# Mixture-of-experts feed-forward and masked attention added to the input

A Trainium2 kernel in raw Bass, and a series of changes to it. Each change is traced through the code, then its result is given.

The first half normalises 2048 rows, routes each to two of eight experts, and scatters them into 128-row tiles in DRAM. SP streams expert weights in seven pieces through two halves of `raw`, and the Pool splits each piece into high and low parts in `whi` and `wlo`. The PE, ACT and DVE then run 39 tiles as a pipeline over eight PSUM banks and store the results in `y_d`. The second half loops over four batches: convolution, projections, attention and output matmuls on the PE, with ACT and DVE emptying the banks, while the Pool gathers expert rows and adds them to the residual. Inside each half, explicit semaphores with running counts order the hand-overs between engines.

## The inputs

The reference program's inputs, by name, type and shape:

~~~text
L0_attn_inputs: float32 [4, 512, 512]
L0_attn_conv_w: float32 [3, 512, 384]
L0_attn_conv_b: float32 [384]
L0_attn_wq: float32 [128, 16, 64]
L0_attn_bq: float32 [16, 64]
L0_attn_wk: float32 [128, 16, 64]
L0_attn_bk: float32 [16, 64]
L0_attn_wv: float32 [128, 16, 64]
L0_attn_bv: float32 [16, 64]
L0_attn_wo: float32 [16, 64, 128]
L0_attn_bo: float32 [128]
L0_attn_proj_w: float32 [128, 512]
L0_attn_proj_b: float32 [512]
L0_ffn_gate_w: float32 [8, 512]
L0_ffn_w1: float32 [8, 800, 512]
L0_ffn_w2: float32 [8, 512, 800]
L0_ffn_w3: float32 [8, 800, 512]
~~~

## The kernel

This version passes the check below. Parts that the changes do not touch are left out, as marked.

~~~python
import concourse.bass as bass
from concourse import mybir
from contextlib import ExitStack
F32 = mybir.dt.float32
F32R = mybir.dt.float32r
I32 = mybir.dt.int32
U32 = mybir.dt.uint32
ALU = mybir.AluOpType
ACT = mybir.ActivationFunctionType
AX = mybir.AxisListType.X
P = 128
BATCH, LEN, DM = 4, 512, 512
TOK = BATCH * LEN
NT = TOK // P
TPB = LEN // P
DC = DM // P
W, H, DH = 128, 16, 64
NE, FF, TOPK = 8, 800, 2
EPS = 1e-5
NEG = -1e9
BIG = 3e38
SCALE = DH ** -0.5
EXPERT_TILES = (TOPK * TOK + (P - 1) * NE) // P
LEAST_TILES = TOPK * TOK // P
SPARE = EXPERT_TILES - LEAST_TILES
SLOTS = EXPERT_TILES * P
NPAD = NE + SPARE
DUMP = SLOTS
FA, FB = 3 * P, FF - 3 * P
AC = (FF + P - 1) // P
FLAST = FF - (AC - 1) * P
PIECES = [(DC * FA, P), (DC * FA, P), (DC * FB, P), (DC * FB, P), (3 * DM, P), (3 * DM, P), (DM, FLAST)]
PIECE_AT = [sum(c for c, _ in PIECES[:i]) for i in range(len(PIECES))]
WCOLS = sum(c for c, _ in PIECES)
NPC = len(PIECES)
RAWW = max(c for c, _ in PIECES)
def build(nc, x, conv_w, columns, wq, wk, wv, bv, wo, proj_w, proj_b, gate, experts, out):
    xn_d = nc.dram_tensor("xn_rows", [TOK, DM], F32, kind="Internal").ap()
    xg_d = nc.dram_tensor("dispatched_rows", [SLOTS + NPAD * P, DM], F32, kind="Internal").ap()
    y_d = nc.dram_tensor("expert_rows", [SLOTS, DM], F32, kind="Internal").ap()
    ctx = ExitStack()
    with ctx:
        def keep(name, shape, dt=F32):
            return ctx.enter_context(nc.sbuf_tensor(name, shape, dt))
# ... lines 45 to 49 left out
        banks = [ctx.enter_context(nc.psum_tensor(f"bank{i}", [P, 512], F32)) for i in range(8)]
        experts_half(nc, t, banks, x, gate, experts, xn_d, xg_d, y_d)
        attention_half(nc, t, banks, x, xn_d, y_d, conv_w, columns, wq, wk, wv, bv, wo,
                       proj_w, proj_b, out)
def three_passes(nc, out, hi, lo, rhi, rlo, first=True, last=True):
    nc.tensor.matmul(out, hi, rhi, start=first, stop=False)
    nc.tensor.matmul(out, hi, rlo, start=False, stop=False)
    return nc.tensor.matmul(out, lo, rhi, start=False, stop=last)
def experts_half(nc, t, banks, x, gate, experts, xn_d, xg_d, y_d):
    ctx = ExitStack()
    with ctx:
        def sb(name, shape, dt=F32):
            return ctx.enter_context(nc.sbuf_tensor(name, shape, dt))
        def sem(name):
            return ctx.enter_context(nc.semaphore(name))
# ... lines 65 to 70 left out
        ysb = sb("ysb", [P, DM])
        tile_waits = sb("tile_waits", [1, EXPERT_TILES], I32)
        tile_slots = sb("tile_slots", [1, EXPERT_TILES], I32)
        released = sb("released", [1, NE], I32)
        slots_at = nc.sbuf_base
        whi, wlo = sb("whi", [P, 2 * WCOLS], F32R), sb("wlo", [P, 2 * WCOLS], F32R)
        at = {"whi": slots_at + 4 * WCOLS, "wlo": slots_at + 12 * WCOLS}
        def front(where, name, shape, dt=F32):
            size = 4
            for n in shape[1:]:
                size *= n
            h = nc.alloc_sbuf_tensor_at(name, shape, dt, offset=at[where])
            at[where] += (size + 31) // 32 * 32
            return h
        xb = front("wlo", "xb", [P, NT, DM])
        zrow = front("wlo", "zrow", [P, DM])
# ... lines 87 to 99 left out
        tails = front("whi", "tails", [P, SPARE])
        tileno = front("whi", "tileno", [1, EXPERT_TILES])
        prob = front("whi", "prob", [P, NT, NE])
        work = front("whi", "work", [P, NT, NE])
# ... lines 104 to 106 left out
        col = front("whi", "col", [P, 4, NT])
        picked = front("whi", "picked", [P, NE])
        need = front("whi", "need", [P, 6, NE])
        needi = front("whi", "needi", [P, NE], I32)
        padf = front("whi", "padf", [P, 3, NPAD])
        pads = front("whi", "pads", [P, NPAD], I32)
        cmp = front("whi", "cmp", [1, EXPERT_TILES, NE - 1])
        texp = front("whi", "texp", [1, EXPERT_TILES])
        texi = front("whi", "texi", [1, EXPERT_TILES], I32)
        assert at["whi"] <= slots_at + 8 * WCOLS and at["wlo"] <= slots_at + 16 * WCOLS
        hA1, hA3, hB1, hB3, tA, tB, tX, yP = banks
        logits, rank, total = tB, yP, hA1
        x_loaded = [sem(f"x_loaded{b}") for b in range(BATCH)]
        gate_loaded = sem("gate_loaded")
        consts = sem("consts")
        pool_turns, sp_turns = sem("pool_turns"), sem("sp_turns")
        dve_chain = sem("dve_chain")
        gate_split = sem("gate_split")
        var_ready, std_ready = sem("var_ready"), sem("std_ready")
        xn_ready = sem("xn_ready")
        xn_stored = sem("xn_stored")
        front_xT, front_hi, front_lo = sem("front_xT"), sem("front_hi"), sem("front_lo")
        logits_done = sem("logits_done")
        shifted, exp_done = sem("shifted"), sem("exp_done")
        picked_ready, rank_done = sem("picked_ready"), sem("rank_done")
        routed = sem("routed")
        sent, padded = sem("sent"), sem("padded")
# ... lines 134 to 139 left out
        aT_done, aT_hi, aT_lo = sem("aT_done"), sem("aT_hi"), sem("aT_lo")
        y_done, y_copied, y_stored = sem("y_done"), sem("y_copied"), sem("y_stored")
        block = ctx.enter_context(nc.Block())
        def piece(sb_tensor, slot_at, i):
            n, parts = PIECES[i]
            return sb_tensor[0:parts, bass.ds(slot_at + PIECE_AT[i], n)]
        @block.sync
        def _(sp):
            for b in range(BATCH):
                sp.dma_start(xb[:, TPB * b:TPB * (b + 1), :],
                             x[b * LEN:(b + 1) * LEN, :].rearrange("(j p) d -> p j d", p=P)).then_inc(x_loaded[b], 16)
                if b == 0:
                    sp.dma_start(gTf[:], gate).then_inc(gate_loaded, 16)
            def load(e, i, half, n):
                w, parts = PIECES[i]
                if n is not None:
                    sp.wait_ge(lo_split, n)
                    if not isinstance(n, int):
                        sp.sem_inc(sp_turns, 1)
                src = experts[bass.ds(e, 1), 0:parts, PIECE_AT[i]:PIECE_AT[i] + w].rearrange("a p w -> (a p) w")
                sp.dma_start(raw[0:parts, half, 0:w], src).then_inc(raw_loaded[half], 16)
            for i in range(NPC + 2):
                load(i // NPC, i % NPC, i % 2, i - 1 if i >= 2 else None)
            for b in range(BATCH):
                sp.wait_ge(xn_ready, TPB * (b + 1))
                sp.dma_start(xn_d[b * LEN:(b + 1) * LEN, :].rearrange("(j p) d -> p j d", p=P),
                             xb[:, TPB * b:TPB * (b + 1), :]).then_inc(xn_stored, 16)
            for i in range(NPC + 2, 2 * NPC):
                load(i // NPC, i % NPC, i % 2, i - 1)
            with sp.Fori(1, NE // 2) as k:
                for i in range(2 * NPC):
                    load(k * 2 + i // NPC, i % NPC, i % 2, k * (2 * NPC) + (i - 1))
            sp.wait_ge(xn_stored, 16 * BATCH)
        @block.gpsimd
        def _(pool):
            g = nc.gpsimd
            g.memset(ident[:], 0.0).then_inc(consts, 1)
            g.memset(less[:], 0.0).then_inc(consts, 1)
            g.memset(ones[:], 1.0).then_inc(consts, 1)
            g.memset(zrow[:], 0.0).then_inc(consts, 1)
            pool.wait_ge(consts, 2)
            g.affine_select(out=ident[:], in_=ident[:], compare_op=ALU.not_equal, fill=1.0, base=0,
                            pattern=[[-1, P]], channel_multiplier=1).then_inc(consts, 1)
            g.affine_select(out=less[:], in_=less[:], compare_op=ALU.is_ge, fill=1.0, base=0,
                            pattern=[[-1, P]], channel_multiplier=1).then_inc(consts, 1)
            ok = dict(allow_small_or_imprecise_dtypes=True)
            g.iota(lane[:], [[1, 1]], base=0, channel_multiplier=1, **ok).then_inc(consts, 1)
            g.iota(eno[:], [[1, NE]], base=-NE, channel_multiplier=0, **ok).then_inc(consts, 1)
            g.iota(dumps[:], [[P, NPAD]], base=DUMP, channel_multiplier=1, **ok).then_inc(consts, 1)
            g.iota(tails[:], [[P, SPARE]], base=0, channel_multiplier=1, **ok).then_inc(consts, 1)
            g.iota(tileno[:], [[1, EXPERT_TILES]], base=0, channel_multiplier=0, **ok).then_inc(consts, 1)
            def after(semaphore, count):
                pool.wait_ge(semaphore, count)
                pool.sem_inc(pool_turns, 1)
            def split(i, half, slot_at, loads, n):
                w, parts = PIECES[i]
                after(raw_loaded[half], loads)
                src = raw[0:parts, half, 0:w]
                hi, lo = piece(whi, slot_at, i), piece(wlo, slot_at, i)
                g.tensor_copy(hi, src).then_inc(hi_split, 1)
                pool.wait_ge(hi_split, n + 1)
                g.tensor_tensor(lo, src, hi.bitcast(F32), ALU.subtract).then_inc(lo_split, 1)
            for i in range(NPC):
                split(i, i % 2, 0, 16 * (i // 2 + 1), i)
            pool.wait_ge(routed, 1)
            for j in range(NPAD):
                g.indirect_dma_start(xg_d[:, :], bass.IndirectOffsetOnAxis(ap=pads[:, j:j + 1].bitcast(U32), axis=0),
                                     zrow[:], None).then_inc(padded, 16)
            for i in range(NT):
                for k in range(TOPK):
                    g.indirect_dma_start(xg_d[:, :],
                                         bass.IndirectOffsetOnAxis(ap=slot[:, k, i:i + 1].bitcast(U32), axis=0),
                                         xb[:, i, :], None).then_inc(sent, 16)
            pool.wait_ge(padded, 16 * NPAD)
            pool.wait_ge(sent, 16 * TOPK * NT)
            pool.wait_ge(xn_stored, 16 * BATCH)
            for i in range(NPC):
                n = NPC + i
                split(i, n % 2, WCOLS, 16 * (n // 2 + 1), n)
            with pool.Fori(1, NE // 2) as k:
                for e in range(2):
                    r = pool.value_load(released[0:1, bass.ds(k * 2 + e, 1)], min_val=0, max_val=EXPERT_TILES)
                    after(y_done, r)
                    for i in range(NPC):
                        n = e * NPC + i
                        split(i, n % 2, e * WCOLS, (k * NPC + (n // 2 + 1)) * 16, k * (2 * NPC) + n)
        @block.tensor
        def _(pe):
            mm = nc.tensor.matmul
            pe.wait_ge(consts, 6)
            def front_transpose(i):
                pe.wait_ge(xn_ready, i + 1)
                if i >= 2:
# ... lines 233 to 254 left out
            mm(rank[:, 0:NT * NE], ones[:], before[:], start=False, stop=True)
            mm(total[:, 0:NE], ones[:], picked[:], start=True, stop=True).then_inc(rank_done, 1)
            def transpose_rows(n):
                pe.wait_ge(row_loaded, n * 16)
                for c in range(DC):
                    last = nc.tensor.transpose(tX[:, c * P:(c + 1) * P], xrow[:, c * P:(c + 1) * P], ident[:])
                last.then_inc(xT_done, 1)
            def up(n, part, base, at):
                f = (FA, FB)[part]
                pe.wait_ge(lo_split, base + (2 * part + 2))
                for w in range(2):
                    bank = ((hA1, hA3), (hB1, hB3))[part][w]
                    for c in range(DC):
                        o = PIECE_AT[2 * part + w] + c * f
                        last = three_passes(nc, bank[:, 0:f], xTh[:, c, :], xTl[:, c, :],
                                            whi[:, bass.ds(at + o, f)], wlo[:, bass.ds(at + o, f)],
                                            c == 0, c == DC - 1)
                last.then_inc((hA_done, hB_done)[part], 1)
            def transpose_act(n):
                pe.wait_ge(actA, n)
                pe.wait_ge(actB, n)
                for c in range(AC):
                    m = min(P, FF - c * P)
                    bank = (tA, tB)[c // 3 if c < 6 else 1]
                    o = c * P if c < 3 else (c - 3) * P
                    last = nc.tensor.transpose(bank[0:m, o:o + P], act[:, c * P:c * P + m], ident[:])
                last.then_inc(aT_done, 1)
            def down(n, base, at):
                pe.wait_ge(lo_split, base + NPC)
                pe.wait_ge(aT_hi, n)
                pe.wait_ge(aT_lo, n)
                pe.wait_ge(y_copied, n - 1)
                for c in range(AC):
                    m = min(P, FF - c * P)
                    o = PIECE_AT[4] + c * DM
                    last = three_passes(nc, yP[:, :], aTh[0:m, c, :], aTl[0:m, c, :],
                                        whi[0:m, bass.ds(at + o, DM)], wlo[0:m, bass.ds(at + o, DM)],
                                        c == 0, c == AC - 1)
                last.then_inc(y_done, 1)
            def place(n):
                base = pe.value_load(tile_waits[0:1, bass.ds(n, 1)], min_val=0, max_val=(NE - 1) * NPC)
                at = pe.value_load(tile_slots[0:1, bass.ds(n, 1)], min_val=0, max_val=WCOLS)
                return base, at
            def tile(n, before=True, after=True):
                base, at = place(n)
                pe.wait_ge(xT_hi, n + 1)
                pe.wait_ge(xT_lo, n + 1)
                up(n, 0, base, at)
                if before:
                    transpose_act(n)
                up(n, 1, base, at)
                if after:
                    transpose_rows(n + 2)
                if before:
                    down(n, *place(n - 1))
            pe.wait_ge(routed, 1)
            transpose_rows(1)
            tile(0, before=False)
            with pe.Fori(1, EXPERT_TILES - 1) as n:
                tile(n)
            tile(EXPERT_TILES - 1, after=False)
            transpose_act(EXPERT_TILES)
            down(EXPERT_TILES, *place(EXPERT_TILES - 1))
        @block.scalar
        def _(a):
            s = nc.scalar
            a.wait_ge(var_ready, 1)
            s.activation(std[:], var[:], ACT.Sqrt).then_inc(std_ready, 1)
            for i in range(NT):
                a.wait_ge(front_xT, i + 1)
                if i >= 2:
                    a.wait_ge(logits_done, i - 1)
                h = (xTh[:], aTh[:, 0:DC, :])[i % 2]
                s.activation(h, (tX, tA)[i % 2][:].rearrange("p (c t) -> p c t", c=DC), ACT.Copy).then_inc(front_hi, 1)
            a.wait_ge(shifted, 1)
            s.activation(prob[:], work[:], ACT.Exp).then_inc(exp_done, 1)
            def load_rows(n):
                a.dma_start(xrow[:], xg_d[bass.ds(n * P, P), :]).then_inc(row_loaded, 16)
            def hi_xT(n):
                a.wait_ge(xT_done, n)
                s.activation(xTh[:], tX[:].rearrange("p (c t) -> p c t", c=DC), ACT.Copy).then_inc(xT_hi, 1)
            def hi_aT(n):
                a.wait_ge(aT_done, n)
                s.activation(aTh[:, 0:3, :], tA[:, 0:3 * P].rearrange("p (c t) -> p c t", c=3), ACT.Copy)
                s.activation(aTh[:, 3:6, :], tB[:, 0:3 * P].rearrange("p (c t) -> p c t", c=3), ACT.Copy)
                s.activation(aTh[0:FLAST, 6, :], tB[0:FLAST, 3 * P:4 * P], ACT.Copy).then_inc(aT_hi, 1)
            def gate_part(n, part):
                a.wait_ge((hA_done, hB_done)[part], n + 1)
                if not isinstance(n, int) or n:
                    a.wait_ge((actA, actB)[part], n)
                f0, f = (0, FA)[part], (FA, FB)[part]
                s.activation(silu[:, f0:f0 + f], (hA1, hB1)[part][:, 0:f], ACT.Silu).then_inc((siluA, siluB)[part], 1)
            def store_y(n):
                a.wait_ge(y_done, n)
                if not isinstance(n, int) or n > 1:
                    a.wait_ge(y_stored, (n - 1) * 16)
                s.activation(ysb[:], yP[:], ACT.Copy).then_inc(y_copied, 1)
                a.wait_ge(y_copied, n)
                a.dma_start(y_d[bass.ds((n - 1) * P, P), :], ysb[:]).then_inc(y_stored, 16)
            def tile(n, before=True, after=True, fetch=True):
                gate_part(n, 0)
                if before:
                    hi_aT(n)
                gate_part(n, 1)
                if after:
                    hi_xT(n + 2)
                    if fetch:
                        load_rows(n + 2)
                if before:
                    store_y(n)
            a.wait_ge(padded, 16 * NPAD)
            a.wait_ge(sent, 16 * TOPK * NT)
            load_rows(0)
            hi_xT(1)
            load_rows(1)
            tile(0, before=False)
            with a.Fori(1, EXPERT_TILES - 2) as n:
                tile(n)
            tile(EXPERT_TILES - 2, fetch=False)
            tile(EXPERT_TILES - 1, after=False)
            hi_aT(EXPERT_TILES)
            store_y(EXPERT_TILES)
            a.wait_ge(y_stored, EXPERT_TILES * 16)
        @block.vector
        def _(d):
            v = nc.vector
            links = [0]
            def link(ins):
                links[0] += 1
                ins.then_inc(dve_chain, 1)
                d.wait_ge(dve_chain, links[0])
            def over_experts(ap):
                return ap.unsqueeze(2).to_broadcast([P, NT, NE])
            def over_tiles(ap):
                return ap.unsqueeze(1).to_broadcast([P, NT, NE])
            d.wait_ge(gate_loaded, 16)
            v.tensor_copy(gTh[:], gTf[:]).then_inc(gate_split, 1)
# ... lines 392 to 409 left out
            def normalise(i):
                v.tensor_scalar(xb[:, i, :], xb[:, i, :], mv[:, i, 0:1], rstd[:, i:i + 1], ALU.subtract, ALU.mult)\
                    .then_inc(xn_ready, 1)
# ... lines 413 to 444 left out
            for i in range(1, NT):
                link(v.tensor_tensor(before[:, i, :], before[:, i - 1, :], work[:, i - 1, :], ALU.add))
            v.tensor_tensor(picked[:], before[:, NT - 1, :], work[:, NT - 1, :], ALU.add).then_inc(picked_ready, 1)
            d.wait_ge(rank_done, 1)
            rows, tiles, ends, starts, cond, spare = (need[:, i, :] for i in range(6))
# ... lines 450 to 476 left out
            v.tensor_copy(pads[:], use)
            link(v.tensor_tensor(cmp[:], ends[0:1, 0:NE - 1].unsqueeze(1).to_broadcast([1, EXPERT_TILES, NE - 1]),
                                 tileno[:].unsqueeze(2).to_broadcast([1, EXPERT_TILES, NE - 1]), ALU.is_le))
            link(v.tensor_reduce(texp[:], cmp[:], AX, ALU.add))
            v.tensor_scalar(tile_waits[:], texp[:], float(NPC), None, ALU.mult)
            link(v.tensor_copy(texi[:], texp[:]))
            link(v.tensor_single_scalar(texi[:], texi[:], 1, op=ALU.bitwise_and))
            v.tensor_scalar(tile_slots[:], texi[:], float(WCOLS), None, ALU.mult)
            link(v.memset(released[:], 0))
            v.tensor_copy(released[0:1, 2:NE], ends[0:1, 0:NE - 2]).then_inc(routed, 1)
            def up_part(n, part):
                d.wait_ge((siluA, siluB)[part], n + 1)
                d.wait_ge((hA_done, hB_done)[part], n + 1)
                if not isinstance(n, int) or n:
                    d.wait_ge(aT_done, n)
                f0, f = (0, FA)[part], (FA, FB)[part]
# ... lines 493 to 498 left out
            def lo_aT(n):
# ... lines 500 to 504 left out
                v.tensor_tensor(aTl[0:FLAST, 6, :], tB[0:FLAST, 3 * P:4 * P],
                                aTh[0:FLAST, 6, :].bitcast(F32), ALU.subtract).then_inc(aT_lo, 1)
            def tile(n, before=True, after=True):
                up_part(n, 0)
                if before:
                    lo_aT(n)
                up_part(n, 1)
                if after:
                    lo_xT(n + 2)
            lo_xT(1)
            tile(0, before=False)
            with d.Fori(1, EXPERT_TILES - 1) as n:
                tile(n)
            tile(EXPERT_TILES - 1, after=False)
            lo_aT(EXPERT_TILES)
def attention_half(nc, t, banks, x, xn_d, y_d, conv_w, columns, wq, wk, wv, bv, wo, proj_w, proj_b, out):
    ctx = ExitStack()
    with ctx:
        def sb(name, shape, dt=F32):
            return ctx.enter_context(nc.sbuf_tensor(name, shape, dt))
        def sem(name):
            return ctx.enter_context(nc.semaphore(name))
        ident, slot, gates = t["ident"], t["slot"], t["gates"]
        TAPS, PROJ = 3, 3
        NO = W * PROJ
        HP = H // 2
        GH = 8
        GP = GH // 2
        STEPS = TPB * H // GH
        LP = LEN + 2
# ... lines 535 to 539 left out
        pwf = qk[:].rearrange("p a b c -> p (a b c)")[:, TAPS * DC * NO:TAPS * DC * NO + PROJ * H * DH]\
            .rearrange("p (a b) -> p a b", b=H * DH)
        xs = sb("xs", [P, 2, DM])
        xTh, xTl = sb("axTh", [P, DC, LP], F32R), sb("axTl", [P, DC, LP], F32R)
        qkvh, qkvl = sb("qkvh", [P, PROJ, LEN], F32R), sb("qkvl", [P, PROJ, LEN], F32R)
# ... lines 545 to 549 left out
        o = sb("o", [P, 2, GH * DH])
        oT = sb("oT", [P, HP, LEN])
        att = sb("att", [P, LEN])
        res = sb("res", [P, 2, DM])
        ye = sb("ye", [P, TOPK, DM])
        idx, gate = sb("idx", [P, TOPK], I32), sb("gate", [P, TOPK])
        mask = sb("mask", [P, P])
        cols = sb("cols", [P, PROJ + 2 * HP + 1])
        cb, bqs, bks, bos = (cols[:, a:z] for a, z in ((0, PROJ), (PROJ, PROJ + HP), (PROJ + HP, PROJ + 2 * HP),
                                                       (PROJ + 2 * HP, PROJ + 2 * HP + 1)))
        bvb, pjb = sb("bvb", [P, H * DH]), sb("pjb", [P, DM])
        pool_turns, sp_turns = sem("a_pool_turns"), sem("a_sp_turns")
        weights_loaded, small_loaded = sem("weights_loaded"), sem("small_loaded")
        weights_hi, weights_lo = sem("weights_hi"), sem("weights_lo")
        bias_scaled, zeroed, masked_ready = sem("bias_scaled"), sem("zeroed"), sem("masked_ready")
        xs_loaded, xs_T = [sem("xs_loaded0"), sem("xs_loaded1")], sem("xs_T")
        x_hi, x_lo = sem("x_hi"), sem("x_lo")
        conv_done, conv_hi, conv_lo = sem("conv_done"), sem("conv_hi"), sem("conv_lo")
        proj_done, q_ready, kv_ready = sem("proj_done"), sem("q_ready"), sem("kv_ready")
        s_done, masked, maxed, p_ready = sem("s_done"), sem("masked"), sem("maxed"), sem("p_ready")
        pT_done, pT_ready, pv_done = sem("pT_done"), sem("pT_ready"), sem("pv_done")
        inv_ready = sem("inv_ready")
        o_ready, oT_done, oT_ready = sem("o_ready"), sem("oT_done"), sem("oT_ready")
        wo_done, att_ready, out_done, out_ready = sem("wo_done"), sem("att_ready"), sem("out_done"), sem("out_ready")
        picked, gathered = sem("picked_cols"), sem("gathered")
        out_stored, res_loaded = ([sem(f"{name}{i}") for i in range(2)] for name in ("out_stored", "res_loaded"))
        scaled, res_ready, pool_chain = sem("scaled"), sem("res_ready"), sem("res_parts")
        block = ctx.enter_context(nc.Block())
        def turn(b, n):
            return b * (TPB // 2) + (n // 2 + 1)
        def batches(eng, body):
            with eng.Fori(0, BATCH - 1) as b:
                body(b, True)
            body(BATCH - 1, False)
        @block.sync
        def _(sp):
            sp.dma_start(cwf, conv_w.rearrange("t (c p) o -> p (t c) o", p=P)).then_inc(weights_loaded, 16)
            for n, w in enumerate((wq, wk, wv)):
                sp.dma_start(pwf[:, n, :], w.rearrange("d h e -> d (h e)")).then_inc(weights_loaded, 16)
            for n in range(TPB):
                if n >= 2:
                    sp.wait_ge(xs_T, n - 1)
                sp.dma_start(xs[:, n % 2, :], xn_d[n * P:(n + 1) * P, :]).then_inc(xs_loaded[n % 2], 16)
            sp.dma_start(wo_s[:], wo.rearrange("h e w -> (h e) w").rearrange("(c p) w -> p c w", p=P)).then_inc(small_loaded, 16)
            sp.dma_start(pj_s[:], proj_w).then_inc(small_loaded, 16)
            def body(b, more):
                if more:
                    for n in range(TPB):
                        i = (b + 1) * TPB + n
                        sp.wait_ge(xs_T, i - 1)
                        sp.sem_inc(sp_turns, 1)
                        sp.dma_start(xs[:, n % 2, :], xn_d[bass.ds(i * P, P), :]).then_inc(xs_loaded[n % 2], 16)
                for n in range(TPB + 2):
                    if n < TPB:
                        i = b * TPB + n
                        if n >= 2:
                            sp.wait_ge(out_stored[n % 2], (turn(b, n) - 1) * 16)
                            sp.sem_inc(sp_turns, 1)
                        sp.dma_start(res[:, n % 2, :], x[bass.ds(i * P, P), :]).then_inc(res_loaded[n % 2], 16)
                    if 1 <= n <= TPB:
                        i = b * TPB + n - 1
                        sp.wait_ge(out_ready, i + 1)
                        sp.sem_inc(sp_turns, 1)
                        sp.dma_start(out[bass.ds(i * P, P), :], res[:, (n - 1) % 2, :]).then_inc(out_stored[(n - 1) % 2], 16)
                for buf in range(2):
                    sp.wait_ge(out_stored[buf], (b + 1) * (TPB // 2 * 16))
                    sp.sem_inc(sp_turns, 1)
            batches(sp, body)
        @block.gpsimd
        def _(pool):
            g = nc.gpsimd
            g.memset(mask[:], BIG).then_inc(masked_ready, 1)
            pool.wait_ge(masked_ready, 1)
            g.affine_select(out=mask[:], in_=mask[:], compare_op=ALU.is_ge, fill=NEG, base=0,
                            pattern=[[-1, P]], channel_multiplier=1).then_inc(masked_ready, 1)
            for z in (xTh, xTl):
                for col in (0, LP - 1):
                    g.memset(z[:, :, col:col + 1].bitcast(F32), 0.0).then_inc(zeroed, 1)
            pool.wait_ge(small_loaded, 16 * SMALL)
            def after(semaphore, count):
                pool.wait_ge(semaphore, count)
                pool.sem_inc(pool_turns, 1)
            def body(b, more):
                for n in range(TPB):
                    i = b * TPB + n
                    if not isinstance(i, int) or i:
                        after(res_ready, i)
                    g.tensor_copy(idx[:], slot[:, :, bass.ds(i, 1)].rearrange("p k a -> p (k a)")).then_inc(picked, 1)
                    g.tensor_copy(gate[:], gates[:, :, bass.ds(i, 1)].rearrange("p k a -> p (k a)")).then_inc(picked, 1)
                    after(picked, (i + 1) * 2)
                    for k in range(TOPK):
                        g.indirect_dma_start(ye[:, k, :], None, y_d[:, :],
                                             bass.IndirectOffsetOnAxis(ap=idx[:, k:k + 1].bitcast(U32), axis=0))\
                            .then_inc(gathered, 16)
                    r = res[:, n % 2, :]
                    pool.wait_ge(res_loaded[n % 2], turn(b, n) * 16)
                    g.tensor_tensor(r, r, pjb[:], ALU.add).then_inc(pool_chain, 1)
                    after(gathered, (i + 1) * (16 * TOPK))
                    for k in range(TOPK):
                        g.tensor_scalar(ye[:, k, :], ye[:, k, :], gate[:, k:k + 1], None, ALU.mult).then_inc(scaled, 1)
                    pool.wait_ge(scaled, (i + 1) * TOPK)
                    pool.wait_ge(pool_chain, i * 2 + 1)
                    g.tensor_tensor(r, r, ye[:, 0, :], ALU.add).then_inc(pool_chain, 1)
                    pool.wait_ge(pool_chain, i * 2 + 2)
                    g.tensor_tensor(r, r, ye[:, 1, :], ALU.add).then_inc(res_ready, 1)
            batches(pool, body)
        def conv_splits():
            for n in range(0, TAPS * DC, 3):
                yield cwh[:, n:n + 3, :], cwl[:, n:n + 3, :], cwf[:, n:n + 3, :]
            for n in range(PROJ):
                yield pwh[:, n, :], pwl[:, n, :], pwf[:, n, :]
        SPLITS = TAPS * DC // 3 + PROJ
        @block.tensor
        def _(pe):
            mm = nc.tensor.matmul
            def transpose_x(b, n):
                i = b * TPB + n
                pe.wait_ge(xs_loaded[n % 2], turn(b, n) * 16)
                if n >= 2:
                    pe.wait_ge(x_hi, i - 1)
                    pe.wait_ge(x_lo, i - 1)
                bank = banks[7 - n % 2]
                for c in range(DC):
                    last = nc.tensor.transpose(bank[:, c * P:(c + 1) * P], xs[:, n % 2, c * P:(c + 1) * P], ident[:])
                last.then_inc(xs_T, 1)
            for n in range(TPB):
                transpose_x(0, n)
            pe.wait_ge(zeroed, 4)
            pe.wait_ge(weights_lo, SPLITS)
            pe.wait_ge(small_loaded, 16 * SMALL)
            def body(b, more):
                pe.wait_ge(x_hi, (b + 1) * TPB)
                pe.wait_ge(x_lo, (b + 1) * TPB)
                if not isinstance(b, int) or b:
                    pe.wait_ge(out_ready, b * TPB)
                for n in range(PROJ):
                    for j in range(TAPS * DC):
                        tap, c = j // DC, j % DC
                        last = three_passes(nc, banks[n][:], cwh[:, j, n * W:(n + 1) * W], cwl[:, j, n * W:(n + 1) * W],
                                            xTh[:, c, tap:tap + LEN], xTl[:, c, tap:tap + LEN],
                                            j == 0, j == TAPS * DC - 1)
                    last.then_inc(conv_done, 1)
                if more:
                    for n in range(TPB):
                        transpose_x(b + 1, n)
                pe.wait_ge(conv_hi, (b + 1) * PROJ)
                pe.wait_ge(conv_lo, (b + 1) * PROJ)
                for r in range(2 * HP + 2 * TPB):
                    if r >= 4:
                        r4 = r - 4
                        if r4 < 2 * HP and r4 % 2 == 0:
                            pe.wait_ge(q_ready, b * HP + (r4 // 2 + 1))
                        elif r4 < 2 * HP:
                            pe.wait_ge(kv_ready, b * (HP + 2 * TPB) + (r4 // 2 + 1))
                        else:
                            pe.wait_ge(kv_ready, b * (HP + 2 * TPB) + (r4 - HP + 1))
# ... lines 706 to 757 left out
                    last.then_inc(pv_done, 1)
                    if g:
                        transpose_o(g - 1)
                transpose_o(STEPS - 1)
                pe.wait_ge(oT_ready, (b + 1) * STEPS)
                for c in range(HP):
                    last = mm(banks[7][:], wo_s[:, c, :], oT[:, c, :], start=c == 0, stop=c == HP - 1)
                last.then_inc(wo_done, 1)
                pe.wait_ge(att_ready, b + 1)
                for n in range(TPB):
                    mm(banks[n][:], att[:, n * P:(n + 1) * P], pj_s[:], start=True, stop=True).then_inc(out_done, 1)
            batches(pe, body)
        @block.scalar
        def _(a):
            sc = nc.scalar
            a.dma_start(cols[:], columns).then_inc(small_loaded, 16)
            a.dma_start(bvb[:], bv.rearrange("h e -> (h e)").rearrange("(n w) -> n w", n=1).to_broadcast([P, H * DH]))\
                .then_inc(small_loaded, 16)
            a.dma_start(pjb[:], proj_b.rearrange("(n w) -> n w", n=1).to_broadcast([P, DM])).then_inc(small_loaded, 16)
            a.wait_ge(weights_loaded, 16 * 4)
            for hi, _, src in conv_splits():
                sc.activation(hi, src, ACT.Copy).then_inc(weights_hi, 1)
            def hi_x(i, n):
                a.wait_ge(xs_T, i + 1)
                sc.activation(xTh[:, :, 1 + n * P:1 + (n + 1) * P], banks[7 - n % 2][:].rearrange("p (c t) -> p c t", c=DC),
                              ACT.Copy).then_inc(x_hi, 1)
            for n in range(TPB):
                hi_x(n, n)
            a.wait_ge(bias_scaled, 1)
            a.wait_ge(small_loaded, 16 * SMALL)
            def body(b, more):
                for n in range(PROJ):
                    a.wait_ge(conv_done, b * PROJ + (n + 1))
                    sc.activation(qkvh[:, n, :], banks[n][:], ACT.Identity, bias=cb[:, n:n + 1]).then_inc(conv_hi, 1)
                if more:
                    for n in range(TPB):
                        hi_x((b + 1) * TPB + n, n)
                NP = 2 * HP + 2 * TPB
                for c in range(HP):
                    a.wait_ge(proj_done, b * NP + (2 * c + 1))
                    sc.activation(qk[:, 0, c, :], banks[2 * c % 4][:], ACT.Identity, bias=bqs[:, c:c + 1], scale=SCALE)\
                        .then_inc(q_ready, 1)
                def exps(g):
                    a.wait_ge(maxed, b * STEPS + (g + 1))
                    for j in range(GH):
                        last = sc.activation(s[:, g % 2, j, :], s[:, g % 2, j, :], ACT.Exp, bias=nmax[:, g % 2, j:j + 1],
                                             accum_out=rsum[:, g % 4, j:j + 1])
                    last.then_inc(p_ready, 1)
                exps(0)
                for g in range(STEPS):
                    if g + 1 < STEPS:
                        exps(g + 1)
                    if g:
                        oT_copy(b, g - 1)
                oT_copy(b, STEPS - 1)
                a.wait_ge(wo_done, b + 1)
                sc.activation(att[:], banks[7][:], ACT.Identity, bias=bos).then_inc(att_ready, 1)
            def oT_copy(b, g):
                a.wait_ge(oT_done, b * STEPS + (g + 1))
                blk, hh = g // 2, g % 2
                sc.activation(oT[:, hh * GP:(hh + 1) * GP, blk * P:(blk + 1) * P],
                              banks[7][:].rearrange("p (c t) -> p c t", c=GP), ACT.Copy).then_inc(oT_ready, 1)
            batches(a, body)
        @block.vector
        def _(d):
# ... lines 823 to 836 left out
            def body(b, more):
                for n in range(PROJ):
                    d.wait_ge(conv_hi, b * PROJ + (n + 1))
                    v.scalar_tensor_tensor(qkvl[:, n, :], banks[n][:], cb[:, n:n + 1], qkvh[:, n, :].bitcast(F32),
                                           ALU.add, ALU.subtract).then_inc(conv_lo, 1)
                if more:
                    for n in range(TPB):
                        lo_x((b + 1) * TPB + n, n)
                NP = 2 * HP + 2 * TPB
                for c in range(HP):
                    d.wait_ge(proj_done, b * NP + (2 * c + 2))
                    v.tensor_scalar(qk[:, 1, c, :], banks[(2 * c + 1) % 4][:], bks[:, c:c + 1], None, ALU.add)\
                        .then_inc(kv_ready, 1)
                for r in range(2 * TPB):
                    d.wait_ge(proj_done, b * NP + (2 * HP + r + 1))
                    half = slice((r % 2) * 512, (r % 2) * 512 + 512)
                    v.tensor_tensor(vh[:, r // 2, half], banks[r % 4][:], bvb[:, half], ALU.add).then_inc(kv_ready, 1)
                def mask_max(g):
                    d.wait_ge(s_done, b * STEPS + (g + 1))
                    for half in range(2):
                        last = v.tensor_tensor(s[:, g % 2, half * GP:(half + 1) * GP, :],
                                               banks[2 * (g % 2) + half][:].rearrange("p (j k) -> p j k", j=GP),
                                               mask[:].unsqueeze(1).to_broadcast([P, GP, P]), ALU.min)
                    last.then_inc(masked, 1)
                    d.wait_ge(masked, b * STEPS + (g + 1))
                    v.tensor_reduce(nmax[:, g % 2, :], s[:, g % 2, :, :], AX, ALU.max, negate=True).then_inc(maxed, 1)
                mask_max(0)
                mask_max(1)
                for g in range(STEPS):
                    d.wait_ge(pT_done, b * STEPS + (g + 1))
                    for half in range(2):
                        last = v.tensor_copy(pT[:, half * GP:(half + 1) * GP, :],
                                             banks[4 + half][:].rearrange("p (j k) -> p j k", j=GP))
                    last.then_inc(pT_ready, 1)
                    v.reciprocal(rinv[:, g % 2, :], rsum[:, g % 4, :]).then_inc(inv_ready, 1)
                    if g + 2 < STEPS:
                        mask_max(g + 2)
                    d.wait_ge(pv_done, b * STEPS + (g + 1))
                    d.wait_ge(inv_ready, b * STEPS + (g + 1))
                    v.tensor_tensor(o[:, g % 2, :].rearrange("p (c a e) -> p c a e", a=2, e=DH),
                                    banks[6][:].rearrange("p (c a e) -> p c a e", a=2, e=DH),
                                    rinv[:, g % 2, :].rearrange("p (a c) -> p c a", a=2).unsqueeze(3)
                                    .to_broadcast([P, GP, 2, DH]), ALU.mult).then_inc(o_ready, 1)
                for n in range(TPB):
                    i = b * TPB + n
                    d.wait_ge(out_done, i + 1)
                    d.wait_ge(res_ready, i + 1)
                    v.tensor_tensor(res[:, n % 2, :], banks[n][:], res[:, n % 2, :], ALU.add).then_inc(out_ready, 1)
            batches(d, body)
SMALL = 5
_OUT = ((TOK, DM), "float32")
def kernel(**inputs):
    import numpy as _np
    import concourse.bacc as _bacc
    from concourse import mybir as _mybir
    from concourse.bass_utils import run_bass_kernel_spmd as _run
    g = {k.replace("L0_attn_", "").replace("L0_ffn_", "ffn_"): _np.asarray(v) for k, v in inputs.items()}
    def chunked(w, rows):
        e, r, c = w.shape
        return w.reshape(e, r // rows, rows, c).transpose(0, 2, 1, 3).reshape(e, rows, -1)
    w1, w3, w2 = (g[k].transpose(0, 2, 1) for k in ("ffn_w1", "ffn_w3", "ffn_w2"))
    last = _np.zeros((NE, P, DM), w2.dtype)
# ... lines 899 to 912 left out
    args = [nc.dram_tensor(f"in_{k}", v.shape, _mybir.dt.from_np(v.dtype), kind="ExternalInput").ap()
            for k, v in arrays.items()]
    out = nc.dram_tensor("out_0", _OUT[0], _mybir.dt.from_np(_np.dtype(_OUT[1])), kind="ExternalOutput").ap()
    build(nc, *args, out)
    r = _run(nc, [{f"in_{k}": v for k, v in arrays.items()}], core_ids=[0])
    return _np.asarray(r.results[0]["out_0"]).reshape(BATCH, LEN, DM)
~~~

## The check

Each version is built for the chip and then run in the instruction-level simulator with its race detector on. The run must end, and the outputs must be finite and agree with the reference within bounds. A version can fail by a data race (a PSUM bank conflict among them), a semaphore race, a deadlock, NaN or inf, wrong values, a read of memory that it has not written, or a refusal by the build. The simulator fills memory that was never written with NaN and refuses most reads of bytes that still belong to an earlier tile.

## Change 1, to the kernel above

This one passes the check and is taken as given; a later change starts from it.

~~~diff
--- before.py
+++ after.py
@@ -218,7 +218,7 @@
                 split(i, n % 2, WCOLS, 16 * (n // 2 + 1), n)
             with pool.Fori(1, NE // 2) as k:
                 for e in range(2):
-                    r = pool.value_load(released[0:1, bass.ds(k * 2 + e, 1)], min_val=0, max_val=EXPERT_TILES)
+                    r = pool.value_load(released[0:1, bass.ds(k * 2 + e, 1)], min_val=1, max_val=EXPERT_TILES)
                     after(y_done, r)
                     for i in range(NPC):
                         n = e * NPC + i
@@ -310,7 +310,8 @@
             pe.wait_ge(routed, 1)
             transpose_rows(1)
             tile(0, before=False)
-            with pe.Fori(1, EXPERT_TILES - 1) as n:
+            tile(1)
+            with pe.Fori(2, EXPERT_TILES - 1) as n:
                 tile(n)
             tile(EXPERT_TILES - 1, after=False)
             transpose_act(EXPERT_TILES)
@@ -368,7 +369,8 @@
             hi_xT(1)
             load_rows(1)
             tile(0, before=False)
-            with a.Fori(1, EXPERT_TILES - 2) as n:
+            tile(1)
+            with a.Fori(2, EXPERT_TILES - 2) as n:
                 tile(n)
             tile(EXPERT_TILES - 2, fetch=False)
             tile(EXPERT_TILES - 1, after=False)
@@ -632,8 +634,6 @@
             def body(b, more):
                 for n in range(TPB):
                     i = b * TPB + n
-                    if not isinstance(i, int) or i:
-                        after(res_ready, i)
                     g.tensor_copy(idx[:], slot[:, :, bass.ds(i, 1)].rearrange("p k a -> p (k a)")).then_inc(picked, 1)
                     g.tensor_copy(gate[:], gates[:, :, bass.ds(i, 1)].rearrange("p k a -> p (k a)")).then_inc(picked, 1)
                     after(picked, (i + 1) * 2)
@@ -652,6 +652,7 @@
                     g.tensor_tensor(r, r, ye[:, 0, :], ALU.add).then_inc(pool_chain, 1)
                     pool.wait_ge(pool_chain, i * 2 + 2)
                     g.tensor_tensor(r, r, ye[:, 1, :], ALU.add).then_inc(res_ready, 1)
+                    after(res_ready, i + 1)
             batches(pool, body)
         def conv_splits():
             for n in range(0, TAPS * DC, 3):
@@ -680,8 +681,6 @@
             def body(b, more):
                 pe.wait_ge(x_hi, (b + 1) * TPB)
                 pe.wait_ge(x_lo, (b + 1) * TPB)
-                if not isinstance(b, int) or b:
-                    pe.wait_ge(out_ready, b * TPB)
                 for n in range(PROJ):
                     for j in range(TAPS * DC):
                         tap, c = j // DC, j % DC
@@ -766,6 +765,7 @@
                 pe.wait_ge(att_ready, b + 1)
                 for n in range(TPB):
                     mm(banks[n][:], att[:, n * P:(n + 1) * P], pj_s[:], start=True, stop=True).then_inc(out_done, 1)
+                pe.wait_ge(out_ready, (b + 1) * TPB)
             batches(pe, body)
         @block.scalar
         def _(a):
~~~

## Change 2, on top of change 1

~~~diff
--- before.py
+++ after.py
@@ -283,7 +283,8 @@
                 pe.wait_ge(lo_split, base + NPC)
                 pe.wait_ge(aT_hi, n)
                 pe.wait_ge(aT_lo, n)
-                pe.wait_ge(y_copied, n - 1)
+                if not isinstance(n, int) or n > 1:
+                    pe.wait_ge(y_copied, n - 1)
                 for c in range(AC):
                     m = min(P, FF - c * P)
                     o = PIECE_AT[4] + c * DM
@@ -690,7 +691,7 @@
                     last.then_inc(conv_done, 1)
                 if more:
                     for n in range(TPB):
-                        transpose_x(b + 1, n)
+                        transpose_x((b + 1) * TPB + n, n)
                 pe.wait_ge(conv_hi, (b + 1) * PROJ)
                 pe.wait_ge(conv_lo, (b + 1) * PROJ)
                 for r in range(2 * HP + 2 * TPB):
@@ -765,7 +766,6 @@
                 pe.wait_ge(att_ready, b + 1)
                 for n in range(TPB):
                     mm(banks[n][:], att[:, n * P:(n + 1) * P], pj_s[:], start=True, stop=True).then_inc(out_done, 1)
-                pe.wait_ge(out_ready, (b + 1) * TPB)
             batches(pe, body)
         @block.scalar
         def _(a):
~~~

The change makes `down` skip its `y_copied` wait for integer `n` of 1, passes `(b + 1) * TPB + n` as the first argument of `transpose_x`, and removes the PE's `out_ready` wait. Two things are to be checked: whether the counts `transpose_x` derives from its arguments match what its semaphores reach, and whether the next batch's matmuls write `banks` only after the vector engine's reads.

`transpose_x(b, n)` treats its first argument as a batch: it waits for `xs_loaded[n % 2]` at `turn(b, n) * 16`, and `turn` is `b * (TPB // 2) + (n // 2 + 1)`. In the first trip of the batch loop, the new call passes `(0 + 1) * 4 + 0` = 4 for n = 0. The wait becomes (4 * 2 + 1) * 16 = 144. SP makes two loads per half and batch, so over four batches `xs_loaded[0]` ends at 128.

On arriving there the PE has finished four calls of `transpose_x`, so `xs_T` is 4. SP loads tiles 4 and 5 behind waits for 3 and 4, which lifts both load semaphores to 48. For tile 6 it needs `xs_T` >= 5, which the blocked transpose would supply. The PE waits for SP and SP waits for the PE: a deadlock.

Removing the `out_ready` wait is a second fault. The next batch's waits on `x_hi` and `x_lo` are met by work that precedes the DVE's final reads of `banks`. That point lies at the end of batch 0, which the PE never reaches.

Verdict: it deadlocks.

Result: the version deadlocked.

~~~text
DeadlockException: Deadlock detected!
simulate(): machine quiescent with 16 timeline(s) still parked — deadlock:
  Core 0: SP waits for PE, PE waits for SP.
  The program has branches, so an instruction said to be still to come may never run.
  Core 0: SP is stuck at I-2825 (EventSemaphore, just before kernel.py:604): xs_T (Sem156) is 4 and must be >= 5. PE I-3377 (Matmult, kernel.py:675) would add 1, but comes 3 instructions after I-3374, where PE is stuck; 3 more instructions would add to it.
  Core 0: PE is stuck at I-3374 (Matmult, kernel.py:675): xs_loaded0 (Sem154) is 48 and must be >= 144. SP I-2812 (DMACopy, kernel.py:604) adds 16 on each pass of its loop, an
~~~

## Change 3, to the kernel above

~~~diff
--- before.py
+++ after.py
@@ -283,7 +283,8 @@
                 pe.wait_ge(lo_split, base + NPC)
                 pe.wait_ge(aT_hi, n)
                 pe.wait_ge(aT_lo, n)
-                pe.wait_ge(y_copied, n - 1)
+                if not isinstance(n, int) or n > 1:
+                    pe.wait_ge(y_copied, n - 1)
                 for c in range(AC):
                     m = min(P, FF - c * P)
                     o = PIECE_AT[4] + c * DM
@@ -368,7 +369,8 @@
             hi_xT(1)
             load_rows(1)
             tile(0, before=False)
-            with a.Fori(1, EXPERT_TILES - 2) as n:
+            tile(1)
+            with a.Fori(2, EXPERT_TILES - 2) as n:
                 tile(n)
             tile(EXPERT_TILES - 2, fetch=False)
             tile(EXPERT_TILES - 1, after=False)
@@ -632,8 +634,6 @@
             def body(b, more):
                 for n in range(TPB):
                     i = b * TPB + n
-                    if not isinstance(i, int) or i:
-                        after(res_ready, i)
                     g.tensor_copy(idx[:], slot[:, :, bass.ds(i, 1)].rearrange("p k a -> p (k a)")).then_inc(picked, 1)
                     g.tensor_copy(gate[:], gates[:, :, bass.ds(i, 1)].rearrange("p k a -> p (k a)")).then_inc(picked, 1)
                     after(picked, (i + 1) * 2)
~~~

The change makes `down` skip its `y_copied` wait for integer `n` of 1, peels `tile(1)` out of the ACT loop, and removes the Pool's `res_ready` wait at the start of each turn. Two things are to be checked: whether the peeled ACT loop keeps every tile's semaphore counts, and whether each gather into `ye` starts only after the previous turn's adds have read it.

`EXPERT_TILES` is 39, so `a.Fori(1, EXPERT_TILES - 2)` ran tiles 1 to 36. Now `tile(1)` stands alone and the loop runs 2 to 36, so tiles 0 to 38 still come once each, in order. With integer 1, `gate_part` keeps its waits for `actA` and `actB` at 1. `store_y(1)` skips only `y_stored` >= 0, which always holds, and raises `y_copied` and `y_stored` as before. The PE loop is not peeled: `down` receives a register, 38 or 39, so its new test always emits the wait.

Within a Pool turn, `scaled` and `pool_chain` are awaited; only the last add, which reads `ye[:, 1, :]`, is not. The next turn issues two `tensor_copy` instructions that raise `picked`, then `after(picked, (i + 1) * 2)`, then the gathers. The Trainium skill, "GPSIMD Engine Reference", states that each Q7 core starts an instruction after finishing its share of the one before, and that an instruction completes when all eight cores are done. The completed copies therefore prove that every core has finished the add, and the gathers overwrite `ye` after it.

Verdict: it passes the check.

Result: the version passed the check.

## Change 4, to the kernel above

~~~diff
--- before.py
+++ after.py
@@ -562,7 +562,7 @@
         weights_loaded, small_loaded = sem("weights_loaded"), sem("small_loaded")
         weights_hi, weights_lo = sem("weights_hi"), sem("weights_lo")
         bias_scaled, zeroed, masked_ready = sem("bias_scaled"), sem("zeroed"), sem("masked_ready")
-        xs_loaded, xs_T = [sem("xs_loaded0"), sem("xs_loaded1")], sem("xs_T")
+        xs_loaded, xs_T = sem("xs_loaded"), sem("xs_T")
         x_hi, x_lo = sem("x_hi"), sem("x_lo")
         conv_done, conv_hi, conv_lo = sem("conv_done"), sem("conv_hi"), sem("conv_lo")
         proj_done, q_ready, kv_ready = sem("proj_done"), sem("q_ready"), sem("kv_ready")
@@ -571,12 +571,9 @@
         inv_ready = sem("inv_ready")
         o_ready, oT_done, oT_ready = sem("o_ready"), sem("oT_done"), sem("oT_ready")
         wo_done, att_ready, out_done, out_ready = sem("wo_done"), sem("att_ready"), sem("out_done"), sem("out_ready")
-        picked, gathered = sem("picked_cols"), sem("gathered")
-        out_stored, res_loaded = ([sem(f"{name}{i}") for i in range(2)] for name in ("out_stored", "res_loaded"))
+        out_stored, res_loaded, picked, gathered = sem("out_stored"), sem("res_loaded"), sem("picked_cols"), sem("gathered")
         scaled, res_ready, pool_chain = sem("scaled"), sem("res_ready"), sem("res_parts")
         block = ctx.enter_context(nc.Block())
-        def turn(b, n):
-            return b * (TPB // 2) + (n // 2 + 1)
         def batches(eng, body):
             with eng.Fori(0, BATCH - 1) as b:
                 body(b, True)
@@ -589,7 +586,7 @@
             for n in range(TPB):
                 if n >= 2:
                     sp.wait_ge(xs_T, n - 1)
-                sp.dma_start(xs[:, n % 2, :], xn_d[n * P:(n + 1) * P, :]).then_inc(xs_loaded[n % 2], 16)
+                sp.dma_start(xs[:, n % 2, :], xn_d[n * P:(n + 1) * P, :]).then_inc(xs_loaded, 16)
             sp.dma_start(wo_s[:], wo.rearrange("h e w -> (h e) w").rearrange("(c p) w -> p c w", p=P)).then_inc(small_loaded, 16)
             sp.dma_start(pj_s[:], proj_w).then_inc(small_loaded, 16)
             def body(b, more):
@@ -598,22 +595,21 @@
                         i = (b + 1) * TPB + n
                         sp.wait_ge(xs_T, i - 1)
                         sp.sem_inc(sp_turns, 1)
-                        sp.dma_start(xs[:, n % 2, :], xn_d[bass.ds(i * P, P), :]).then_inc(xs_loaded[n % 2], 16)
+                        sp.dma_start(xs[:, n % 2, :], xn_d[bass.ds(i * P, P), :]).then_inc(xs_loaded, 16)
                 for n in range(TPB + 2):
                     if n < TPB:
                         i = b * TPB + n
                         if n >= 2:
-                            sp.wait_ge(out_stored[n % 2], (turn(b, n) - 1) * 16)
+                            sp.wait_ge(out_stored, (i - 1) * 16)
                             sp.sem_inc(sp_turns, 1)
-                        sp.dma_start(res[:, n % 2, :], x[bass.ds(i * P, P), :]).then_inc(res_loaded[n % 2], 16)
+                        sp.dma_start(res[:, n % 2, :], x[bass.ds(i * P, P), :]).then_inc(res_loaded, 16)
                     if 1 <= n <= TPB:
                         i = b * TPB + n - 1
                         sp.wait_ge(out_ready, i + 1)
                         sp.sem_inc(sp_turns, 1)
-                        sp.dma_start(out[bass.ds(i * P, P), :], res[:, (n - 1) % 2, :]).then_inc(out_stored[(n - 1) % 2], 16)
-                for buf in range(2):
-                    sp.wait_ge(out_stored[buf], (b + 1) * (TPB // 2 * 16))
-                    sp.sem_inc(sp_turns, 1)
+                        sp.dma_start(out[bass.ds(i * P, P), :], res[:, (n - 1) % 2, :]).then_inc(out_stored, 16)
+                sp.wait_ge(out_stored, (b + 1) * (TPB * 16))
+                sp.sem_inc(sp_turns, 1)
             batches(sp, body)
         @block.gpsimd
         def _(pool):
@@ -642,7 +638,7 @@
                                              bass.IndirectOffsetOnAxis(ap=idx[:, k:k + 1].bitcast(U32), axis=0))\
                             .then_inc(gathered, 16)
                     r = res[:, n % 2, :]
-                    pool.wait_ge(res_loaded[n % 2], turn(b, n) * 16)
+                    pool.wait_ge(res_loaded, (i + 1) * 16)
                     g.tensor_tensor(r, r, pjb[:], ALU.add).then_inc(pool_chain, 1)
                     after(gathered, (i + 1) * (16 * TOPK))
                     for k in range(TOPK):
@@ -662,9 +658,8 @@
         @block.tensor
         def _(pe):
             mm = nc.tensor.matmul
-            def transpose_x(b, n):
-                i = b * TPB + n
-                pe.wait_ge(xs_loaded[n % 2], turn(b, n) * 16)
+            def transpose_x(i, n):
+                pe.wait_ge(xs_loaded, (i + 1) * 16)
                 if n >= 2:
                     pe.wait_ge(x_hi, i - 1)
                     pe.wait_ge(x_lo, i - 1)
@@ -673,7 +668,7 @@
                     last = nc.tensor.transpose(bank[:, c * P:(c + 1) * P], xs[:, n % 2, c * P:(c + 1) * P], ident[:])
                 last.then_inc(xs_T, 1)
             for n in range(TPB):
-                transpose_x(0, n)
+                transpose_x(n, n)
             pe.wait_ge(zeroed, 4)
             pe.wait_ge(weights_lo, SPLITS)
             pe.wait_ge(small_loaded, 16 * SMALL)
@@ -691,7 +686,7 @@
                     last.then_inc(conv_done, 1)
                 if more:
                     for n in range(TPB):
-                        transpose_x(b + 1, n)
+                        transpose_x((b + 1) * TPB + n, n)
                 pe.wait_ge(conv_hi, (b + 1) * PROJ)
                 pe.wait_ge(conv_lo, (b + 1) * PROJ)
                 for r in range(2 * HP + 2 * TPB):
~~~

The change replaces the semaphore pairs `xs_loaded`, `res_loaded` and `out_stored` with one semaphore each, counted over all tiles, and passes the tile number to `transpose_x`. Two things are to be checked: whether an `xs_loaded` count proves that the buffer `transpose_x` reads has landed, and whether a `res_loaded` count proves the same for the half of `res` that the Pool reads.

SP's opening loop issues the loads of tiles 0 and 1 into `xs[:, 0, :]` and `xs[:, 1, :]` back to back, because `sp.wait_ge(xs_T, n - 1)` begins at n = 2. Both now carry `.then_inc(xs_loaded, 16)`. The PE's `transpose_x(0, 0)` waits for `xs_loaded` >= 16 and reads `xs[:, 0, :]`.

The Trainium skill, "DMA: Bandwidth & Descriptors", states that a 128-partition DMA runs on 16 SDMA engines, each adding 1 when its own share has landed, and that two DMAs in flight on one semaphore can fill each other's count. Eight engines that finish both loads make 16 while the other eight have landed nothing. The count does not prove that tile 0 is in `xs`, so the wait is a semaphore race, and a chip could transpose stale rows.

`res_loaded` has the same fault. At n = 0 and n = 1 SP loads both halves of `res` before any wait of that loop, and the Pool's wait for 16 can be filled by either. The `xs` wait is met first: SP issues the first batch's `xs` loads ahead of every `res` load.

Verdict: it fails with a semaphore race.

Result: the version failed with a semaphore race.

~~~text
SemaphoreRace: PE (I-2883) waits for semaphore $154 xs_loaded >= 16, which can be met by SP (I-2454) (incremented it to 16) and also by SP (I-2455) (incremented it to 32): on hardware the wait may pass after either.
~~~

## Change 5, to the kernel above

~~~diff
--- before.py
+++ after.py
@@ -119,7 +119,7 @@
         x_loaded = [sem(f"x_loaded{b}") for b in range(BATCH)]
         gate_loaded = sem("gate_loaded")
         consts = sem("consts")
-        pool_turns, sp_turns = sem("pool_turns"), sem("sp_turns")
+        pool_turns = sem("pool_turns")
         dve_chain = sem("dve_chain")
         gate_split = sem("gate_split")
         var_ready, std_ready = sem("var_ready"), sem("std_ready")
@@ -154,8 +154,6 @@
                 w, parts = PIECES[i]
                 if n is not None:
                     sp.wait_ge(lo_split, n)
-                    if not isinstance(n, int):
-                        sp.sem_inc(sp_turns, 1)
                 src = experts[bass.ds(e, 1), 0:parts, PIECE_AT[i]:PIECE_AT[i] + w].rearrange("a p w -> (a p) w")
                 sp.dma_start(raw[0:parts, half, 0:w], src).then_inc(raw_loaded[half], 16)
             for i in range(NPC + 2):
@@ -558,11 +556,11 @@
         cb, bqs, bks, bos = (cols[:, a:z] for a, z in ((0, PROJ), (PROJ, PROJ + HP), (PROJ + HP, PROJ + 2 * HP),
                                                        (PROJ + 2 * HP, PROJ + 2 * HP + 1)))
         bvb, pjb = sb("bvb", [P, H * DH]), sb("pjb", [P, DM])
-        pool_turns, sp_turns = sem("a_pool_turns"), sem("a_sp_turns")
+        pool_turns, sp_turns = sem("apool_turns"), sem("sp_turns")
         weights_loaded, small_loaded = sem("weights_loaded"), sem("small_loaded")
         weights_hi, weights_lo = sem("weights_hi"), sem("weights_lo")
         bias_scaled, zeroed, masked_ready = sem("bias_scaled"), sem("zeroed"), sem("masked_ready")
-        xs_loaded, xs_T = [sem("xs_loaded0"), sem("xs_loaded1")], sem("xs_T")
+        xs_loaded, xs_T = sem("xs_loaded"), sem("xs_T")
         x_hi, x_lo = sem("x_hi"), sem("x_lo")
         conv_done, conv_hi, conv_lo = sem("conv_done"), sem("conv_hi"), sem("conv_lo")
         proj_done, q_ready, kv_ready = sem("proj_done"), sem("q_ready"), sem("kv_ready")
@@ -571,12 +569,9 @@
         inv_ready = sem("inv_ready")
         o_ready, oT_done, oT_ready = sem("o_ready"), sem("oT_done"), sem("oT_ready")
         wo_done, att_ready, out_done, out_ready = sem("wo_done"), sem("att_ready"), sem("out_done"), sem("out_ready")
-        picked, gathered = sem("picked_cols"), sem("gathered")
-        out_stored, res_loaded = ([sem(f"{name}{i}") for i in range(2)] for name in ("out_stored", "res_loaded"))
+        out_stored, res_loaded, picked, gathered = sem("out_stored"), sem("res_loaded"), sem("picked_cols"), sem("gathered")
         scaled, res_ready, pool_chain = sem("scaled"), sem("res_ready"), sem("res_parts")
         block = ctx.enter_context(nc.Block())
-        def turn(b, n):
-            return b * (TPB // 2) + (n // 2 + 1)
         def batches(eng, body):
             with eng.Fori(0, BATCH - 1) as b:
                 body(b, True)
@@ -589,7 +584,7 @@
             for n in range(TPB):
                 if n >= 2:
                     sp.wait_ge(xs_T, n - 1)
-                sp.dma_start(xs[:, n % 2, :], xn_d[n * P:(n + 1) * P, :]).then_inc(xs_loaded[n % 2], 16)
+                sp.dma_start(xs[:, n % 2, :], xn_d[n * P:(n + 1) * P, :]).then_inc(xs_loaded, 16)
             sp.dma_start(wo_s[:], wo.rearrange("h e w -> (h e) w").rearrange("(c p) w -> p c w", p=P)).then_inc(small_loaded, 16)
             sp.dma_start(pj_s[:], proj_w).then_inc(small_loaded, 16)
             def body(b, more):
@@ -598,22 +593,20 @@
                         i = (b + 1) * TPB + n
                         sp.wait_ge(xs_T, i - 1)
                         sp.sem_inc(sp_turns, 1)
-                        sp.dma_start(xs[:, n % 2, :], xn_d[bass.ds(i * P, P), :]).then_inc(xs_loaded[n % 2], 16)
+                        sp.dma_start(xs[:, n % 2, :], xn_d[bass.ds(i * P, P), :]).then_inc(xs_loaded, 16)
                 for n in range(TPB + 2):
                     if n < TPB:
                         i = b * TPB + n
                         if n >= 2:
-                            sp.wait_ge(out_stored[n % 2], (turn(b, n) - 1) * 16)
+                            sp.wait_ge(out_stored, (i - 1) * 16)
                             sp.sem_inc(sp_turns, 1)
-                        sp.dma_start(res[:, n % 2, :], x[bass.ds(i * P, P), :]).then_inc(res_loaded[n % 2], 16)
+                        sp.dma_start(res[:, n % 2, :], x[bass.ds(i * P, P), :]).then_inc(res_loaded, 16)
                     if 1 <= n <= TPB:
                         i = b * TPB + n - 1
                         sp.wait_ge(out_ready, i + 1)
                         sp.sem_inc(sp_turns, 1)
-                        sp.dma_start(out[bass.ds(i * P, P), :], res[:, (n - 1) % 2, :]).then_inc(out_stored[(n - 1) % 2], 16)
-                for buf in range(2):
-                    sp.wait_ge(out_stored[buf], (b + 1) * (TPB // 2 * 16))
-                    sp.sem_inc(sp_turns, 1)
+                        sp.dma_start(out[bass.ds(i * P, P), :], res[:, (n - 1) % 2, :]).then_inc(out_stored, 16)
+                sp.wait_ge(out_stored, (b + 1) * (TPB * 16))
             batches(sp, body)
         @block.gpsimd
         def _(pool):
@@ -642,7 +635,7 @@
                                              bass.IndirectOffsetOnAxis(ap=idx[:, k:k + 1].bitcast(U32), axis=0))\
                             .then_inc(gathered, 16)
                     r = res[:, n % 2, :]
-                    pool.wait_ge(res_loaded[n % 2], turn(b, n) * 16)
+                    pool.wait_ge(res_loaded, (i + 1) * 16)
                     g.tensor_tensor(r, r, pjb[:], ALU.add).then_inc(pool_chain, 1)
                     after(gathered, (i + 1) * (16 * TOPK))
                     for k in range(TOPK):
@@ -662,9 +655,8 @@
         @block.tensor
         def _(pe):
             mm = nc.tensor.matmul
-            def transpose_x(b, n):
-                i = b * TPB + n
-                pe.wait_ge(xs_loaded[n % 2], turn(b, n) * 16)
+            def transpose_x(i, n):
+                pe.wait_ge(xs_loaded, (i + 1) * 16)
                 if n >= 2:
                     pe.wait_ge(x_hi, i - 1)
                     pe.wait_ge(x_lo, i - 1)
@@ -673,7 +665,7 @@
                     last = nc.tensor.transpose(bank[:, c * P:(c + 1) * P], xs[:, n % 2, c * P:(c + 1) * P], ident[:])
                 last.then_inc(xs_T, 1)
             for n in range(TPB):
-                transpose_x(0, n)
+                transpose_x(n, n)
             pe.wait_ge(zeroed, 4)
             pe.wait_ge(weights_lo, SPLITS)
             pe.wait_ge(small_loaded, 16 * SMALL)
@@ -691,7 +683,7 @@
                     last.then_inc(conv_done, 1)
                 if more:
                     for n in range(TPB):
-                        transpose_x(b + 1, n)
+                        transpose_x((b + 1) * TPB + n, n)
                 pe.wait_ge(conv_hi, (b + 1) * PROJ)
                 pe.wait_ge(conv_lo, (b + 1) * PROJ)
                 for r in range(2 * HP + 2 * TPB):
~~~

The change merges the pairs `xs_loaded`, `res_loaded` and `out_stored` into single semaphores, renames two turn semaphores, and removes `sp_turns` increments in `load` and after the last `out_stored` wait. Two things are to be checked: whether the `lo_split` wait alone orders loads into `raw`, and whether each `xs_loaded` or `res_loaded` count proves that the buffer about to be read has landed.

The last looped load of `raw` is k = 3, i = 13: piece 55, half 1, behind `sp.wait_ge(lo_split, n)` with n = 3 * 14 + 12 = 54. The Pool raises `lo_split` once per piece, in strict FIFO order, so 54 means pieces 0 to 53 are split. Piece 53 was the previous user of half 1. Every earlier looped load has the same distance of two pieces, so this place holds without `sem_inc(sp_turns, 1)`.

In `attention_half`, SP loads tiles 0 and 1 into the two halves of `xs` without a wait between them, and both add 16 to the single `xs_loaded`. The PE's `transpose_x(0, 0)` waits for 16 before reading half 0. By the Trainium skill, "DMA: Bandwidth & Descriptors", each of a load's 16 engines adds 1 by itself, and a later DMA's early completions can fill an earlier one's count. Ten increments from tile 0 and six from tile 1 pass the wait with part of tile 0 missing.

That is a semaphore race on `xs_loaded`. `res_loaded` repeats it for two `res` loads in flight, but SP issues those afterwards.

Verdict: it fails with a semaphore race.

Result: the version failed with a semaphore race.

~~~text
SemaphoreRace: PE (I-2867) waits for semaphore $153 xs_loaded >= 16, which can be met by SP (I-2440) (incremented it to 16) and also by SP (I-2441) (incremented it to 32): on hardware the wait may pass after either.
~~~
